# A change to a kernel

A Trainium2 kernel in Tile for eight cores. Each change is traced through the code before it is run; then its result is given, and at the end why.

## The inputs

From the reference program:

~~~python
kernel_name = 'mk_perceiver_d1_seqx_r2_522e7c'
~~~

The reference program's inputs, by name, type and shape, before any split over the cores:

~~~text
x: bfloat16 [1, 256, 512]
ctx_1024: bfloat16 [1, 25088, 512]
L0_xattn_Wq: bfloat16 [512, 512]
L0_xattn_Wk: bfloat16 [512, 512]
L0_xattn_Wv: bfloat16 [512, 512]
L0_xattn_gq: bfloat16 [32]
L0_xattn_bq: bfloat16 [32]
L0_xattn_gk: bfloat16 [32]
L0_xattn_bk: bfloat16 [32]
L0_xattn_Wp: bfloat16 [512, 512]
L0_xattn_bp: bfloat16 [512]
L0_attn_qkv_w: bfloat16 [512, 1536]
L0_attn_qkv_b: bfloat16 [1536]
L0_attn_out_w: bfloat16 [512, 512]
L0_attn_out_b: bfloat16 [512]
L0_ffn_ln_g: bfloat16 [512]
L0_ffn_ln_b: bfloat16 [512]
L0_ffn_router_w: bfloat16 [512, 8]
L0_ffn_up_W: bfloat16 [8, 512, 2048]
L0_ffn_up_b: bfloat16 [8, 2048]
L0_ffn_down_W: bfloat16 [8, 2048, 512]
L0_ffn_down_b: bfloat16 [8, 512]
L0_ffn_spec0_W: bfloat16 [2, 2048, 2048]
L0_ffn_spec0_b: bfloat16 [2, 2048]
L0_ffn_ln0_g: bfloat16 [2, 2048]
L0_ffn_ln0_b: bfloat16 [2, 2048]
L0_ffn_spec1a_W: bfloat16 [2, 2048, 1024]
L0_ffn_spec1a_b: bfloat16 [2, 1024]
L0_ffn_spec1b_W: bfloat16 [2, 1024, 2048]
L0_ffn_spec1b_b: bfloat16 [2, 2048]
L0_ffn_ln1_g: bfloat16 [2, 2048]
L0_ffn_ln1_b: bfloat16 [2, 2048]
L0_ffn_spec2_W: bfloat16 [2, 2048, 2048]
L0_ffn_spec2_b: bfloat16 [2, 2048]
~~~

## The kernel

This version passes the check below. Parts that the changes do not touch are left out, as marked.

~~~python
from contextlib import ExitStack
import ml_dtypes
import numpy as np
import concourse.bass as bass
from concourse import mybir
BF = mybir.dt.bfloat16
F32 = mybir.dt.float32
I32 = mybir.dt.int32
ACT = mybir.ActivationFunctionType
OP = mybir.AluOpType
ALL = ("core_a", "core_b", "hbm")
GRP = [list(range(8))]
AX = mybir.AxisListType.X
def input_shard_spec():
    p = "L0_ffn_"
    s = {"ctx_1024": (None, ALL, None)}
    s[p + "up_W"] = (None, None, ALL)
    s[p + "up_b"] = (None, ALL)
    s[p + "down_W"] = (None, ALL, None)
    for n in ("spec0_W", "spec1a_W", "spec1b_W", "spec2_W"):
        s[p + n] = (None, None, ALL)
    for n in ("spec0_b", "ln0_g", "ln0_b", "spec1a_b", "spec1b_b", "ln1_g", "ln1_b", "spec2_b"):
        s[p + n] = (None, ALL)
    return s
def kernel(tc, ins, outs):
    nc = tc.nc
    V, S, P, G, D = nc.vector, nc.scalar, nc.tensor, nc.gpsimd, nc.sync
    pid = nc.sync.partition_id()
    f = lambda n: ins["L0_ffn_" + n]
    xa = lambda n: ins["L0_xattn_" + n]
    la = lambda n: ins["L0_attn_" + n]
    x, ctx, out = ins["x"], ins["ctx_1024"], outs[0]
    cen = np.zeros((128, 128), np.float32)
    for g in range(4):
        cen[32 * g:32 * g + 32, 32 * g:32 * g + 32] = np.eye(32) - 1 / 32
    msk = np.zeros((8, 128, 2, 32), np.float32)
    for c in range(8):
        for r in range(8):
            for h in range(2):
                for p in range(16):
                    msk[c, r * 16 + p, h] = (r * 32 + h * 16 + p) <= (c * 32 + np.arange(32))
    cst = np.concatenate([np.eye(128, dtype=np.float32), cen], 1).astype(ml_dtypes.bfloat16)
    cst_d = nc.inline_tensor(cst, name="cst_c")
    msk_d = nc.inline_tensor(msk.astype(ml_dtypes.bfloat16), name="msk_c")
    idf_d = nc.inline_tensor(np.eye(128, dtype=np.float32), name="idf_c")
    es = ExitStack()
    with es:
# ... lines 48 to 245 stand in the diff
                            ("lng", f("ln_g").rearrange("(a p) -> a p", p=128)),
                            ("lnb", f("ln_b").rearrange("(a p) -> a p", p=128)),
# ... lines 248 to 290 stand in the diff
            with tc.collective(replica_groups=GRP, shared_outs=[d for d, _, _ in pairs], sems=1) as cc:
                (r,) = cc.sems
                tot = 0
                for d, s, pat in pairs:
                    kw = dict(sizes=pat[1]) if pat[1] else {}
                    kw[kind] = pat[0]
                    tot += cc.remote_dma_broadcast_einops(d, s, remote_sem=r, **kw)
                cc.wait_inc(r, tot, acquire=[d for d, _, _ in pairs])
        AG = ("R p f -> S p R f", None)
        A2A = ("R p S f -> S p R f", None)
        PT_ = ExitStack()
        B = PT_.enter_context(tc.sbuf_pool(name="s2", bufs=1))
        PT = PT_.enter_context(tc.psum_pool(name="ps2", bufs=1))
        oall = B.tile([128, 8, 128], BF, name="oall")
        bcast([(oall[:], osb[:].rearrange("p s j q -> p s (j q)"), A2A)], "rearrange")
        def pt(name, tag="pt", shape=(128, 4, 32), dt=F32, bufs=2):
            return PT.tile(list(shape), dt, name=name, tag=tag, bufs=bufs)
        def reduce8(src, name):
            ps = pt(name)
            for r in range(8):
                P.matmul(ps[:].rearrange("p j q -> p (j q)"), lhsT=ident, rhs=src[:, r], start=r == 0, stop=r == 7)
            return ps
        ps = reduce8(oall, "osum")
        oT = B.tile([128, 4, 32], BF, name="oT")
        V.tensor_copy(oT[:], ps[:])
        def proj(w, n, src, name, off=0):
            ps = pt(name, tag="pj", shape=(128, n, 32), bufs=1)
            for o in range(n):
                for c in range(4):
                    P.matmul(ps[:, o], lhsT=w[:, c, off + o * 128:off + o * 128 + 128], rhs=src[:, c],
                             start=o == 0 and c == 0, stop=c == 3, skip_group_check=True)
            return ps
        ps = proj(wpT, 4, oT, "wp")
        x1 = B.tile([128, 4, 32], F32, name="x1")
        V.tensor_tensor(out=x1[:], in0=ps[:], in1=xTp[:], op=OP.add)
        def lnT(src, name):
            ps = pt(name + "m", shape=(128, 32))
            for c in range(4):
                P.matmul(ps[:], lhsT=onesf[:], rhs=src[:, c], start=c == 0, stop=c == 3)
            d = B.tile([128, 4, 32], F32, name=name + "d")
            V.tensor_tensor(out=d[:], in0=src[:], in1=ps[:].unsqueeze(1).to_broadcast([128, 4, 32]), op=OP.subtract)
            q = B.tile([128, 4, 32], F32, name=name + "q")
            V.tensor_mul(q[:], d[:], d[:])
            ps = pt(name + "v", shape=(128, 32))
            for c in range(4):
                P.matmul(ps[:], lhsT=onesf[:], rhs=q[:, c], start=c == 0, stop=c == 3)
            ve = B.tile([128, 32], F32, name=name + "ve")
            V.tensor_scalar(ve[:], ps[:], 1e-5, None, OP.add)
            r = B.tile([128, 32], F32, name=name + "r")
            rsqrt(B, ve[:], r[:], [128, 32], 3, name + "n")
            return d, r, ve
        def bc4(a):
            return a.unsqueeze(1).to_broadcast([128, 4, 32])
        d1, r1, _ = lnT(x1, "l1")
        xl = B.tile([128, 4, 32], BF, name="xl")
        V.tensor_tensor(out=xl[:], in0=d1[:], in1=bc4(r1[:]), op=OP.mult)
        ps = proj(qkvw, 8, xl, "qk")
        z = B.tile([128, 8, 32], F32, name="z")
        V.tensor_tensor(out=z[:], in0=ps[:], in1=col("qkb", 0, 8).unsqueeze(2).to_broadcast([128, 8, 32]), op=OP.add)
        vps = pt("vps", tag="vps", shape=(32, 512), bufs=1)
        for c in range(4):
            P.matmul(vps[:], lhsT=xl[:, c], rhs=qkvw[:, c, 1024:], start=c == 0, stop=False)
        P.matmul(vps[:], lhsT=ones[:1, :32], rhs=vb[:], start=False, stop=True)
        va = B.tile([32, 16, 33], BF, name="va")
        V.memset(va[:, :, 32:], 1.0)
        S.copy(va[:, :, :32], vps[:].rearrange("p (h d) -> p h d", d=32))
        zn = B.tile([128, 8, 32], F32, name="zn")
        V.tensor_scalar(zn[:], z[:], 0.0, None, OP.min)
        ze = B.tile([128, 8, 32], F32, name="ze")
        S.activation(ze[:], zn[:], ACT.Exp)
        S.activation(dum[:], ze[0:1, 0, 0:1], ACT.Gelu)
        qk = B.tile([128, 8, 32], BF, name="qk")
        V.scalar_tensor_tensor(qk[:].rearrange("p a b -> p (a b)"), z[:].rearrange("p a b -> p (a b)"), 0.0,
                               ze[:].rearrange("p a b -> p (a b)"), OP.max, OP.add)
        kall = B.tile([128, 8, 4, 32], BF, name="kall")
        vaug = B.tile([128, 2, 16, 33], BF, name="vaug")
        bcast([(kall[:].rearrange("p r j q -> p r (j q)"), qk[:, 4:].rearrange("p j q -> p (j q)"), AG),
               (vaug[:].rearrange("p h a b -> p h (a b)"), va[:].rearrange("p a b -> p (a b)"),
                ("R (h p) f -> S (R p) h f", {"h": 2}))], "repeat")
        kst = B.tile([128, 4, 2, 8, 16], BF, name="kst")
        for j in range(4):
            (V.tensor_copy if j % 2 else S.copy)(kst[:, j].rearrange("p h r k -> p r h k"),
                                                 kall[:, :, j].rearrange("p r (h k) -> p r h k", h=2))
        sc = pt("sc", tag="sc", shape=(128, 4, 2, 4, 2, 32), bufs=1)
        scs = B.tile([128, 4, 4, 2, 32], BF, name="scs")
        av = pt("av", tag="vps", shape=(128, 4, 33), bufs=1)
        for g in range(4):
            for j in range(4):
                for h in range(2):
                    P.matmul(sc[:, g, 0, j, h], lhsT=kst[32 * g:32 * g + 32, j, h].rearrange("p r k -> p (r k)"),
                             rhs=qk[32 * g:32 * g + 32, j], start=True, stop=True, tile_position=(32 * g, 0))
        for g in range(4):
            V.tensor_tensor(out=scs[:, g], in0=sc[:, g, 0], in1=mask[:].unsqueeze(1).to_broadcast([128, 4, 2, 32]), op=OP.mult)
        for g in range(4):
            for j in range(4):
                for h in range(2):
                    P.matmul(av[32 * g:32 * g + 32, j], lhsT=scs[:, g, j, h], rhs=vaug[:, h, 4 * j + g],
                             start=j == 0 and h == 0, stop=h == 1, tile_position=(0, 32 * g), skip_group_check=True)
        nr = B.tile([128, 4, 1], F32, name="nr")
        V.tensor_scalar(nr[:], av[:, :, 32:], 1e-6, None, OP.add)
        V.reciprocal(nr[:], nr[:])
        ao = B.tile([128, 4, 32], BF, name="ao")
        V.tensor_tensor(out=ao[:], in0=av[:, :, :32], in1=nr[:].to_broadcast([128, 4, 32]), op=OP.mult)
        aT = B.tile([128, 4, 32], BF, name="aT")
        V.transpose(aT[:].rearrange("p j q -> p (j q)"), ao[:].rearrange("p j q -> p (j q)"))
        ps = proj(outw, 4, aT, "ow")
        x2 = B.tile([128, 4, 32], F32, name="x2")
        V.tensor_tensor(out=x2[:], in0=ps[:], in1=x1[:], op=OP.add)
        V.tensor_tensor(out=x2[:], in0=x2[:], in1=col("ob", 0, 4).unsqueeze(2).to_broadcast([128, 4, 32]), op=OP.add)
        d2, r2, ve2 = lnT(x2, "l2")
        hid = B.tile([128, 4, 32], F32, name="hid")
        V.tensor_tensor(out=hid[:], in0=d2[:], in1=bc4(r2[:]), op=OP.mult)
        vh = B.tile([128, 32], F32, name="vh")
        V.tensor_scalar(vh[:], ve2[:], -1e-5, None, OP.add)
        V.tensor_mul(vh[:], vh[:], r2[:])
        V.tensor_mul(vh[:], vh[:], r2[:])
        V.tensor_scalar(vh[:], vh[:], 1e-5, None, OP.add)
        rh = B.tile([128, 32], F32, name="rh")
        rsqrt(B, vh[:], rh[:], [128, 32], 3, "l3")
        nxf = B.tile([128, 4, 32], F32, name="nxf")
        V.tensor_tensor(out=nxf[:], in0=hid[:], in1=bc4(rh[:]), op=OP.mult)
        V.tensor_tensor(out=nxf[:], in0=nxf[:], in1=col("lng", 0, 4).unsqueeze(2).to_broadcast([128, 4, 32]), op=OP.mult)
        nx = B.tile([128, 4, 32], BF, name="nx")
        V.tensor_tensor(out=nx[:], in0=nxf[:], in1=col("lnb", 0, 4).unsqueeze(2).to_broadcast([128, 4, 32]), op=OP.add)
        xh = W.tile([128, 4, 32], F32, name="xh")
        G.tensor_tensor(out=xh[:], in0=x2[:], in1=hid[:], op=OP.add)
        nxa = W.tile([128, 8, 4, 32], BF, name="nxa")
        bcast([(nxa[:].rearrange("p r j q -> p r (j q)"), nx[:].rearrange("p j q -> p (j q)"), AG)], "repeat")
        lg = pt("lg", shape=(32, 8))
        for c in range(4):
            P.matmul(lg[:], lhsT=nx[:, c], rhs=rw[:, c], start=c == 0, stop=c == 3)
# ... lines 422 to 424 left out
        V.max(out=m8[:], in_=lgs[:])
        mid = B.tile([32, 1], F32, name="mid")
        V.tensor_tensor(out=mid[:], in0=m8[:, 0:1], in1=m8[:, 1:2], op=OP.add)
        V.tensor_scalar(mid[:], mid[:], 0.5, None, OP.mult)
        ld = B.tile([32, 8], F32, name="ld")
        V.tensor_scalar(ld[:], lgs[:], mid[:], None, OP.subtract)
        S.activation(ld[:], ld[:], ACT.Tanh)
        V.tensor_scalar(ld[:], ld[:], 0.5, 0.5, OP.mult, OP.add)
# ... lines 433 to 435 left out
        V.tensor_tensor(out=wt[:], in0=wm[:], in1=ld[:], op=OP.mult)
        ps = pt("wb", shape=(128, 8, 32))
        for e in range(8):
            P.matmul(ps[:, e], lhsT=wt[:, e:e + 1].to_broadcast([32, 128]), rhs=ident[:32, :32], start=True, stop=True,
                     skip_group_check=True)
# ... lines 441 to 444 left out
        ps = pt("wtp", shape=(8, 32), dt=BF)
        P.transpose(ps[:], wt[:], ident[:32, :32])
        wT = W.tile([8, 32], BF, name="wT")
        V.tensor_copy(wT[:], ps[:])
        PT_.close()
        B = es.enter_context(tc.sbuf_pool(name="s3", bufs=1))
        PF = es.enter_context(tc.psum_pool(name="ps3", bufs=1))
        yp = PF.tile([128, 4, 256], F32, name="yp")
        def fz(name, shape=(128, 2, 256), dt=F32, tag="z", bufs=2):
            return PF.tile(list(shape), dt, name=name, tag=tag, bufs=bufs)
        def up(e, dst):
            ps = fz("up", tag="z")
            for i in range(2):
                for c in range(4):
                    P.matmul(ps[:, i], lhsT=mw["up"][:, e, c, i * 128:i * 128 + 128], rhs=nxa[:, :, c, :],
                             start=i == 0 and c == 0, stop=c == 3, skip_group_check=True)
            for i in range(2):
                S.activation(dst[:, i], ps[:, i], ACT.Gelu, bias=col("up_b", 2 * e + i))
        ydone = [0]
        def down(e, h2):
            hw = B.tile([128, 2, 256], BF, name="hw%d" % e, tag="hw", bufs=2)
            for i in range(2):
                V.tensor_tensor(out=hw[:, i].rearrange("p (r q) -> p r q", r=8), in0=h2[:, i].rearrange("p (r q) -> p r q", r=8),
                                in1=wB[:, :, e], op=OP.mult)
            for o in range(4):
                for i in range(2):
                    P.matmul(yp[:, o], lhsT=mw["down"][:, e, i, o * 128:o * 128 + 128], rhs=hw[:, i],
                             start=ydone[0] == 0 and i == 0 and o % 2 == 0, stop=False, skip_group_check=True)
            ydone[0] += 1
        def ag(src, name, tag, shape, bufs):
            dst = B.tile(shape, BF, name=name, tag=tag, bufs=bufs)
            bcast([(dst[:].rearrange("p r i q -> p r (i q)") if len(shape) == 4 else dst[:],
                    src[:].rearrange("p i q -> p (i q)") if len(shape) == 4 else src[:], AG)], "repeat")
            return dst
# ... lines 479 to 481 left out
        for e in (1, 5, 0, 4, 2, 6):
            h = own("h1_%d" % e, "h1")
            up(e, h)
            H[e] = ag(h, "H%d" % e, "H", [128, 8, 2, 256], 4)
        for e in (3, 7):
            h = own("h2_%d" % e)
            up(e, h)
            down(e, h)
        def spec(w, Hs, nk):
            ps = fz("sp", tag="z")
            for i in range(2):
                for k in range(nk):
                    P.matmul(ps[:, i], lhsT=w[:, k, i * 128:i * 128 + 128], rhs=Hs(k), start=i == 0 and k == 0, stop=k == nk - 1,
                             skip_group_check=True)
            return ps
        def ln_stats(ps, b, name):
            zz = B.tile([128, 2, 2, 256], BF, name="zz" + name, tag="zz", bufs=4)
            for i in range(2):
                S.activation(zz[:, 0, i], ps[:, i], ACT.Identity, bias=col(*b(i)))
            V.tensor_mul(zz[:, 1], zz[:, 0], zz[:, 0])
            sp_ = fz("st", (128, 2, 2), tag="m")
            for t in range(2):
                for k in range(2):
                    for i in range(2):
                        P.matmul(sp_[:, t, k:k + 1], lhsT=zz[:, k, i, t * 128:t * 128 + 128], rhs=ones[:, :1],
                                 start=t == 0 and k == 0 and i == 0, stop=i == 1, skip_group_check=True)
# ... lines 508 to 510 left out
        def ln_apply(zz, st, name):
# ... lines 512 to 514 left out
            V.tensor_reduce(out=r[:].rearrange("p t k -> p (t k)"), in_=sa[:].rearrange("p r k -> p k r"), axis=AX, op=OP.add)
            V.tensor_scalar(r[:], r[:], 1 / 2048, None, OP.mult)
            vr = B.tile([128, 2], F32, name="vr" + name, tag="vr", bufs=2)
            V.tensor_mul(vr[:], r[:, :, 0], r[:, :, 0])
            V.tensor_tensor(out=vr[:], in0=r[:, :, 1], in1=vr[:], op=OP.subtract)
            V.tensor_scalar(vr[:], vr[:], 0.0, 1e-5, OP.max, OP.add)
            ab = B.tile([128, 2, 2], F32, name="ab" + name, tag="ab", bufs=2)
            rsqrt(B, vr[:], ab[:, 0], [128, 2], 3, "lnr")
            V.tensor_mul(ab[:, 1], r[:, :, 0], ab[:, 0])
            ps = fz("lb", (128, 2, 2, 128), tag="m")
            for k in range(2):
                for t in range(2):
                    P.matmul(ps[:, k, t], lhsT=ab[:, k, t:t + 1].to_broadcast([128, 128]), rhs=idf[:], start=True, stop=True,
                             skip_group_check=True)
            zh = B.tile([128, 2, 256], BF, name="zh" + name, tag="zh", bufs=2)
            tm = B.tile([128, 2, 256], F32, name="tm" + name, tag="tm", bufs=2)
            V.tensor_tensor(out=tm[:], in0=zz[:, 0], in1=ps[:, 0].rearrange("p t q -> p (t q)").unsqueeze(1).to_broadcast([128, 2, 256]), op=OP.mult)
            V.tensor_tensor(out=zh[:], in0=tm[:], in1=ps[:, 1].rearrange("p t q -> p (t q)").unsqueeze(1).to_broadcast([128, 2, 256]), op=OP.subtract)
            return zh
        t1 = {}
        for n, e in enumerate((1, 5)):
            ps = fz("s1a", (128, 256), tag="z")
            for k in range(16):
                P.matmul(ps[:], lhsT=mw["spec1a"][:, n, k], rhs=H[e][:, k // 2, k % 2], start=k == 0, stop=k == 15)
            t = B.tile([128, 256], BF, name="t1_%d" % e, tag="t1", bufs=2)
            S.activation(t[:], ps[:], ACT.Gelu, bias=col("spec1a_b", n))
# ... lines 541 to 543 left out
        for n, e in enumerate((0, 4)):
            ps = spec(mw["spec0"][:, n], lambda k: H[e][:, k // 2, k % 2], 16)
            _, sts[e] = ln_stats(ps, lambda i: ("spec0_b", 2 * n + i), str(e))
        for n, e in enumerate((1, 5)):
            ps = spec(mw["spec1b"][:, n], lambda k: t1[e][:, k], 8)
            _, sts[e] = ln_stats(ps, lambda i: ("spec1b_b", 2 * n + i), str(e))
        zhs = {e: ln_apply(*sts[e], str(e)) for e in (0, 4, 1, 5)}
        for n, e in enumerate((2, 6)):
            ps = spec(mw["spec2"][:, n], lambda k: H[e][:, k // 2, k % 2], 16)
            h = own("h2_%d" % e)
            for i in range(2):
                S.activation(h[:, i], ps[:, i], ACT.Gelu, bias=col("spec2_b", 2 * n + i))
            down(e, h)
        for n, e in enumerate((0, 4)):
            h = own("h2_%d" % e)
            for i in range(2):
                S.activation(h[:, i], zhs[e][:, i], ACT.Gelu, bias=col("ln0_b", 2 * n + i), scale=col("ln0_g", 2 * n + i))
            down(e, h)
        for n, e in enumerate((1, 5)):
            h = own("h2_%d" % e)
            for i in range(2):
                V.tensor_scalar(h[:, i], zhs[e][:, i], col("ln1_g", 2 * n + i), col("ln1_b", 2 * n + i), OP.mult, OP.add)
            down(e, h)
        ysb = B.tile([128, 8, 4, 32], BF, name="ysb")
        for h, e in ((0, V.tensor_copy), (2, S.copy)):
# ... lines 569 to 571 left out
        ps = fz("ysum", (128, 4, 32), tag="m")
        for r in range(8):
            P.matmul(ps[:].rearrange("p j q -> p (j q)"), lhsT=ident, rhs=yall[:, r], start=r == 0, stop=r == 7)
        for o in range(4):
            P.matmul(ps[:, o], lhsT=dnb[:, o * 128:o * 128 + 128], rhs=wT[:], start=False, stop=True, skip_group_check=True)
        fin = B.tile([128, 4, 32], F32, name="fin")
        V.tensor_tensor(out=fin[:], in0=ps[:], in1=xh[:], op=OP.add)
        ps = fz("finT", (32, 4, 128), tag="m")
        for c in range(4):
            P.matmul(ps[:, c], lhsT=fin[:, c], rhs=idf[:], start=True, stop=True, skip_group_check=True)
# ... lines 582 to 585 left out
        D.dma_start(out=out[0].rearrange("(r p) c -> p r c", p=32), in_=fa[:])
~~~

## The check

Each version is built for the chip and then run in the instruction-level simulator with its race detector on. The run must end, and the outputs must be finite and agree with the reference within bounds. A version can fail by a data race, a semaphore race, a deadlock, NaN or inf, wrong values, a read of memory that it has not written, or a refusal by the build. The simulator fills memory that was never written with NaN and refuses most reads of bytes that still belong to an earlier tile. Tile gives a tile its slot at its first write; tiles of one tag take their slots in the order in which the code first writes them, while other ready work may be reordered; a deadlock over slots is found when the kernel is built.

## Change 1, to the kernel above

~~~diff
--- before.py
+++ after.py
@@ -48,198 +48,218 @@
         W = es.enter_context(tc.sbuf_pool(name="persist", bufs=1))
         def T(shape, dt=BF, name=None):
             return W.tile(shape, dt, name=name)
-        def rsqrt(pool, xin, yout, shape, iters, tag):
+        def rsqrt(pool, xin, yout, shape, iters, tag, flat=False):
             y = pool.tile(shape, F32, name=tag + "_y", tag=tag + "_y")
             t = pool.tile(shape, F32, name=tag + "_t", tag=tag + "_t")
-            V.tensor_scalar(y[:].bitcast(I32), xin.bitcast(I32), -0.5, float(0x5F3759DF), OP.mult, OP.add)
+            fl = (lambda a: a.rearrange("p a b -> p (a b)")) if flat else (lambda a: a)
+            xin, yout, y, t = fl(xin), fl(yout), fl(y[:]), fl(t[:])
+            V.tensor_scalar(y.bitcast(I32), xin.bitcast(I32), -0.5, float(0x5F3759DF), OP.mult, OP.add)
             for i in range(iters):
-                V.scalar_tensor_tensor(t[:], y[:], -0.5, y[:], OP.mult, OP.mult)
-                V.tensor_mul(t[:], t[:], xin)
-                V.scalar_tensor_tensor(yout if i == iters - 1 else y[:], t[:], 1.5, y[:], OP.add, OP.mult)
-        cstt = T([128, 256], name="cstt")
-        D.dma_start(out=cstt[:], in_=cst_d[:])
-        ident, cent = cstt[:, :128], cstt[:, 128:]
-        qbd = T([128, 16, 256], name="qbd")
-        G.memset(qbd[:], 0.0)
-        wkv = T([128, 4, 1024], name="wkv")
+                V.scalar_tensor_tensor(t, y, -0.5, y, OP.mult, OP.mult)
+                V.tensor_mul(t, t, xin)
+                V.scalar_tensor_tensor(yout if i == iters - 1 else y, t, 1.5, y, OP.add, OP.mult)
+        wkT, wvT = T([128, 4, 512], name="wkT"), T([128, 4, 512], name="wvT")
         wpT = T([128, 4, 512], name="wpT")
-        gcol = T([128, 4], F32, name="gcol")
+        qT = T([128, 4, 256], name="qT")
+        q3 = T([128, 4, 256], name="q3")
         ones = T([128, 128], name="ones")
-        V.memset(ones[:], 1.0)
         onesf = T([128, 128], F32, name="onesf")
-        V.memset(onesf[:], 1.0 / 512)
         xown = T([32, 512], name="xown")
         xTp = T([128, 4, 32], F32, name="xTp")
         cols = T([128, 80], F32, name="cols")
-        st1 = ExitStack()
-        A = st1.enter_context(tc.sbuf_pool(name="s1", bufs=1))
-        PS = st1.enter_context(tc.psum_pool(name="ps1", bufs=1))
-        xn_ = A.tile([128, 2, 512], BF, name="xnat")
-        S.dma_start(out=xn_[:], in_=x[0].rearrange("(t p) c -> p t c", p=128))
-        wnat = {}
-        for i, n in enumerate(("Wk", "Wq", "Wv", "Wp")):
-            wnat[n] = A.tile([128, 4, 512], BF, name="nat" + n, tag="wnat", bufs=2)
-        D.dma_start(out=wnat["Wk"][:], in_=xa("Wk").rearrange("(o p) c -> p o c", p=128))
-        S.dma_start(out=wnat["Wq"][:], in_=xa("Wq").rearrange("(o p) c -> p o c", p=128))
-        gr = A.tile([4, 4, 32], BF, name="gr")
-        for i, n in enumerate(("gq", "bq", "gk", "bk")):
-            S.dma_start(out=gr[i:i + 1], in_=xa(n).rearrange("(a b d) -> a b d", a=1, b=1).to_broadcast([1, 4, 32]))
-        cs = A.tile([128, 512], BF, name="cs")
-        G.memset(cs[:], 0.0)
-        D.dma_start(out=cs[:64], in_=ctx[0, 3072:3136])
-        D.dma_start(out=wnat["Wv"][:], in_=xa("Wv").rearrange("(o p) c -> p o c", p=128))
-        main = ctx[0, 0:3072].rearrange("(p t) c -> p t c", t=24)
-        cch = []
-        for c in range(6):
-            t = A.tile([128, 4, 512], BF, name="cch%d" % c, tag="cch", bufs=3)
-            cch.append(t)
-        def load_chunk(c):
-            D.dma_start(out=cch[c][:], in_=main[:, 4 * c:4 * c + 4])
-        load_chunk(0)
-        load_chunk(1)
-        D.dma_start(out=wnat["Wp"][:], in_=xa("Wp").rearrange("(o p) c -> p o c", p=128))
-        def mt(dt=F32, name="mt"):
-            return PS.tile([128, 512] if dt == F32 else [128, 4, 128], dt, name=name, tag="mt", bufs=2)
-        ev = [0]
-        def evac(o, i):
-            ev[0] += 1
-            if ev[0] % 2:
-                V.tensor_copy(o, i)
-            else:
-                S.copy(o, i)
-        gps = mt(BF, "gps")
-        P.transpose(gps[:, 0, :4], gr[:].rearrange("a b d -> a (b d)"), ident[:4, :4])
-        V.tensor_copy(gcol[:], gps[:, 0, :4])
-        gq, bq, gk, bk = [gcol[:, i:i + 1] for i in range(4)]
+        dum = T([1, 1], F32, name="dum")
+        cstt = T([128, 256], name="cstt")
+        ident, cent = cstt[:, :128], cstt[:, 128:]
+        gcol = T([128, 4], F32, name="gcol")
         gqs = T([128, 2], F32, name="gqs")
-        V.tensor_scalar(gqs[:], gcol[:, 0:2], 32 ** -0.5, None, OP.mult)
-        wqT = A.tile([128, 4, 512], BF, name="wqT")
-        def prep_w(nat, dst, r):
-            for c in range(4):
-                ps = mt()
-                for o in range(4):
-                    P.matmul(ps[:, o * 128:o * 128 + 128], lhsT=nat[:, o, c * 128:c * 128 + 128], rhs=r,
-                             start=True, stop=True)
-                evac(dst(c), ps[:])
-        prep_w(wnat["Wk"], lambda c: wkv[:, c, :512], cent)
-        xst = A.tile([128, 2, 6], F32, name="xst")
-        xmv = A.tile([128, 2, 2], F32, name="xmv")
-        for t in range(2):
-            V.bn_stats(out=xst[:, t], in_=xn_[:, t])
-            V.bn_aggr(out=xmv[:, t], in_=xst[:, t])
-        xve = A.tile([128, 2], F32, name="xve")
-        V.tensor_scalar(xve[:], xmv[:, :, 1], 1e-5, None, OP.add)
-        xrs = A.tile([128, 2], F32, name="xrs")
-        rsqrt(A, xve[:], xrs[:], [128, 2], 3, "rx")
-        xln = A.tile([128, 2, 512], BF, name="xln")
-        xlT = A.tile([128, 4, 256], BF, name="xlT")
-        for t in range(2):
-            V.tensor_scalar(xln[:, t], xn_[:, t], xmv[:, t, 0:1], xrs[:, t:t + 1], OP.subtract, OP.mult)
-            ps = mt(BF)
-            for c in range(4):
-                P.transpose(ps[:, c], xln[:, t, c * 128:c * 128 + 128], ident)
-            evac(xlT[:, :, t * 128:t * 128 + 128], ps[:])
-        prep_w(wnat["Wq"], lambda c: wqT[:, c], cent)
-        for t in range(2):
-            ps = mt()
-            for c in range(4):
-                P.matmul(ps[:], lhsT=xlT[:, c, t * 128:t * 128 + 128], rhs=wqT[:, c], start=c == 0, stop=c == 3)
-            qc = A.tile([128, 512], F32, name="qc", bufs=2)
-            V.tensor_copy(qc[:], ps[:])
-            qsq = A.tile([128, 512], F32, name="qsq", bufs=1)
-            V.tensor_mul(qsq[:], qc[:], qc[:])
-            qss = A.tile([128, 16], F32, name="qss", bufs=2)
-            V.tensor_reduce(out=qss[:], in_=qsq[:].rearrange("p (h d) -> p h d", d=32), axis=AX, op=OP.add)
-            V.tensor_scalar(qss[:], qss[:], 1 / 32, 1e-5, OP.mult, OP.add)
-            qrs = A.tile([128, 16], F32, name="qrs", bufs=2)
-            rsqrt(A, qss[:], qrs[:], [128, 16], 3, "rq")
-            qn = A.tile([128, 512], BF, name="qn", bufs=2)
-            V.tensor_tensor(out=qn[:].rearrange("p (h d) -> p h d", d=32), in0=qc[:].rearrange("p (h d) -> p h d", d=32),
-                            in1=qrs[:].unsqueeze(2).to_broadcast([128, 16, 32]), op=OP.mult)
-            ps = mt(BF)
-            for j in range(4):
-                P.transpose(ps[:, j], qn[:, j * 128:j * 128 + 128], ident)
-            for g in range(4):
-                r = slice(32 * g, 32 * g + 32)
-                dst = qbd[r].rearrange("p (j g) q -> p j g q", g=4)[:, :, g, t * 128:t * 128 + 128]
-                V.tensor_scalar(dst, ps[r], gqs[r, 0:1], gqs[r, 1:2], OP.mult, OP.add)
-        prep_w(wnat["Wv"], lambda c: wkv[:, c, 512:], ident)
-        OT = PS.tile([128, 4, 256], F32, name="OT")
-        def prep(src):
-            tp = mt(BF)
-            for c in range(4):
-                P.transpose(tp[:, c], src[:, c * 128:c * 128 + 128], ident)
-            cT = A.tile([128, 4, 128], BF, name="cT", bufs=3)
-            V.tensor_copy(cT[:], tp[:])
-            kp = mt()
-            for c in range(4):
-                P.matmul(kp[:], lhsT=cT[:, c], rhs=wkv[:, c, :512], start=c == 0, stop=c == 3)
-            kc = A.tile([128, 512], BF, name="kc", bufs=3)
-            V.tensor_copy(kc[:], kp[:])
-            vp = mt()
-            for c in range(4):
-                P.matmul(vp[:], lhsT=cT[:, c], rhs=wkv[:, c, 512:], start=c == 0, stop=c == 3)
-            vv = A.tile([128, 512], BF, name="vv", bufs=4)
-            V.tensor_copy(vv[:], vp[:])
-            sq = A.tile([128, 512], BF, name="sq", bufs=2)
-            G.tensor_mul(sq[:], kc[:], kc[:])
-            ss = A.tile([128, 16], F32, name="ss", bufs=2)
-            V.tensor_reduce(out=ss[:], in_=sq[:].rearrange("p (h d) -> p h d", d=32), axis=AX, op=OP.add)
-            V.tensor_scalar(ss[:], ss[:], 1 / 32, 1e-5, OP.mult, OP.add)
-            rs = A.tile([128, 16], BF, name="rs", bufs=2)
-            rsqrt(A, ss[:], rs[:], [128, 16], 2, "rk")
-            kn = A.tile([128, 512], BF, name="kn", bufs=2)
-            G.tensor_tensor(out=kn[:].rearrange("p (h d) -> p h d", d=32), in0=kc[:].rearrange("p (h d) -> p h d", d=32),
-                            in1=rs[:].unsqueeze(2).to_broadcast([128, 16, 32]), op=OP.mult)
-            tp = mt(BF)
-            for j in range(4):
-                P.transpose(tp[:, j], kn[:, j * 128:j * 128 + 128], ident)
-            kh = A.tile([128, 4, 128], BF, name="kh", bufs=3)
-            V.tensor_scalar(kh[:], tp[:], gk, bk, OP.mult, OP.add)
-            return kh, vv
-        first = [True]
-        def attn(kh, vv, last):
-            ats = []
-            for j in range(4):
-                sp = PS.tile([128, 2, 512], F32, name="sp", bufs=2)
-                for gp in range(2):
-                    P.matmul(sp[:, gp], lhsT=kh[:, j], rhs=qbd[:, 4 * j + 2 * gp:4 * j + 2 * gp + 2].rearrange("p a q -> p (a q)"),
-                             start=True, stop=True)
-                at = A.tile([128, 4, 256], BF, name="at", bufs=6)
-                S.activation(at[:].rearrange("p (a b) q -> p a (b q)", b=2), sp[:], ACT.Sigmoid)
-                ats.append(at)
-            for j in range(4):
-                for g in range(4):
-                    P.matmul(OT[32 * g:32 * g + 32, j], lhsT=vv[:, (4 * j + g) * 32:(4 * j + g) * 32 + 32], rhs=ats[j][:, g],
-                             start=first[0] and j % 2 == 0, stop=last, tile_position=(0, 32 * g), skip_group_check=True)
-            first[0] = False
-        LA = 2
-        srcs = [cs[:]] + [cch[c][:, t] for c in range(6) for t in range(4)]
-        ready = [prep(srcs[i]) for i in range(LA)]
-        mw = {}
-        def load_moe():
-            mw["up"] = T([128, 8, 4, 256], name="up")
-            for e in range(8):
-                D.dma_start(out=mw["up"][:, e], in_=f("up_W")[e].rearrange("(c p) n -> p c n", p=128))
-            for n, k, w in (("spec1a", 16, 128), ("spec0", 16, 256), ("spec2", 16, 256), ("spec1b", 8, 256)):
-                mw[n] = T([128, 2, k, w], name=n)
-                for e in range(2):
-                    D.dma_start(out=mw[n][:, e], in_=f(n + "_W")[e].rearrange("(k p) n -> p k n", p=128))
-            mw["down"] = T([128, 8, 2, 512], name="down")
-            for e in range(8):
-                D.dma_start(out=mw["down"][:, e], in_=f("down_W")[e].rearrange("(i p) n -> p i n", p=128))
         qkvw = T([128, 4, 1536], name="qkvw")
         outw = T([128, 4, 512], name="outw")
         rw = T([128, 4, 8], name="rw")
         dnb = T([8, 512], name="dnb")
         vb = T([1, 512], name="vb")
-        rows = A.tile([80, 128], BF, name="rows")
         mask = T([128, 2, 32], name="mask")
         idf = T([128, 128], F32, name="idf")
+        osb = T([128, 8, 4, 32], name="osb")
+        mw = {n: T([128, 8 if n in ("up", "down") else 2, k, w], name=n) for n, k, w in
+              (("up", 4, 256), ("spec1a", 16, 128), ("spec0", 16, 256), ("spec1b", 8, 256), ("spec2", 16, 256), ("down", 2, 512))}
         R = {}
+        st1 = ExitStack()
+        st1.enter_context(tc.manual_schedule(engines={mybir.EngineType.PE, mybir.EngineType.DVE, mybir.EngineType.Pool,
+                                                      mybir.EngineType.Activation, mybir.EngineType.SP}))
+        A = st1.enter_context(tc.sbuf_pool(name="s1", bufs=1))
+        ps0 = ExitStack()
+        P0 = ps0.enter_context(tc.psum_pool(name="ps0", bufs=1))
+        xn_ = A.tile([128, 2, 512], BF, name="xnat")
+        wk_n = A.tile([128, 4, 512], BF, name="wk_n")
+        wq_n = A.tile([128, 4, 512], BF, name="wq_n")
+        gr = A.tile([4, 4, 32], BF, name="gr")
+        rows = A.tile([80, 128], BF, name="rows")
+        cT = [A.tile([128, 4, 512], BF, name="cT%d" % c, tag="cT", bufs=3) for c in range(6)]
+        cTs = A.tile([128, 4, 128], BF, name="cTs")
+        V.memset(ones[:], 1.0)
+        S.activation(dum[:], ones[0:1, 0:1], ACT.Sigmoid)
+        S.dma_start(out=cstt[:], in_=cst_d[:])
+        S.dma_start(out=xn_[:], in_=x[0].rearrange("(t p) c -> p t c", p=128))
+        D.dma_start(out=wq_n[:], in_=xa("Wq").rearrange("(o p) c -> p o c", p=128))
+        D.dma_start(out=wk_n[:], in_=xa("Wk").rearrange("(o p) c -> p o c", p=128))
+        def load_chunk(c):
+            D.dma_start_transpose(out=cT[c][:], in_=ctx[0, 512 * c:512 * c + 512])
+        load_chunk(0)
+        D.dma_start_transpose(out=wvT[:], in_=xa("Wv")[:])
+        load_chunk(1)
+        for i, n in enumerate(("gq", "bq", "gk", "bk")):
+            S.dma_start(out=gr[i:i + 1], in_=xa(n).rearrange("(a b d) -> a b d", a=1, b=1).to_broadcast([1, 4, 32]))
+        V.memset(onesf[:], 1.0 / 512)
+        G.memset(q3[:], 0.0)
+        G.memset(cTs[:], 0.0)
+        def mt(dt=F32, name="mt"):
+            return P0.tile([128, 512] if dt == F32 else [128, 4, 128], dt, name=name, tag="mt", bufs=8)
+        wqT = A.tile([128, 4, 512], BF, name="wqT")
+        def prep_w(nat, dst):
+            for c in range(4):
+                ps = mt()
+                for o in range(4):
+                    P.matmul(ps[:, o * 128:o * 128 + 128], lhsT=nat[:, o, c * 128:c * 128 + 128], rhs=cent, start=True, stop=True)
+                (V.tensor_copy if c % 2 else S.copy)(dst[:, c], ps[:])
+        xst = A.tile([128, 2, 6], F32, name="xst")
+        xmv = A.tile([128, 2, 2], F32, name="xmv")
+        xln = A.tile([128, 2, 512], BF, name="xln")
+        xlT = A.tile([128, 4, 256], BF, name="xlT")
+        for t in range(2):
+            V.bn_stats(out=xst[:, t], in_=xn_[:, t])
+        for t in range(2):
+            V.bn_aggr(out=xmv[:, t], in_=xst[:, t])
+        for t in range(2):
+            V.tensor_scalar(xln[:, t], xn_[:, t], xmv[:, t, 0:1], None, OP.subtract)
+        prep_w(wq_n, wqT)
+        for t in range(2):
+            ps = mt(BF)
+            for c in range(4):
+                P.transpose(ps[:, c], xln[:, t, c * 128:c * 128 + 128], ident)
+            V.tensor_copy(xlT[:, :, t * 128:t * 128 + 128], ps[:])
+        ss4 = A.tile([128, 4, 16], F32, name="ss4")
+        sq4 = A.tile([128, 4, 512], BF, name="sq4")
+        r4 = A.tile([128, 4, 16], F32, name="r4")
+        n4 = A.tile([128, 4, 512], BF, name="n4")
+        p4 = []
+        for t in range(2):
+            ps = mt()
+            for c in range(4):
+                P.matmul(ps[:], lhsT=xlT[:, c, t * 128:t * 128 + 128], rhs=wqT[:, c], start=c == 0, stop=c == 3)
+            S.activation(sq4[:, t], ps[:], ACT.Square)
+            p4.append(ps)
+        prep_w(wk_n, wkT)
+        def cTile(t):
+            return cTs[:] if t == 24 else cT[t // 4][:, :, (t % 4) * 128:(t % 4) * 128 + 128]
+        for t in range(2):
+            ps = mt()
+            for c in range(4):
+                P.matmul(ps[:], lhsT=cTile(t)[:, c], rhs=wkT[:, c], start=c == 0, stop=c == 3)
+            S.activation(sq4[:, 2 + t], ps[:], ACT.Square)
+            p4.append(ps)
+        h32 = lambda a: a.rearrange("p (h d) -> p h d", d=32)
+        xve = A.tile([128, 2], F32, name="xve")
+        V.tensor_scalar(xve[:], xmv[:, :, 1], 1e-5, 1e-5, OP.add, OP.mult)
+        for h in range(2):
+            V.tensor_reduce(out=ss4[:, 2 * h:2 * h + 2], in_=sq4[:, 2 * h:2 * h + 2].rearrange("p t (h d) -> p t h d", d=32), axis=AX, op=OP.add)
+        for t in range(2):
+            V.tensor_scalar(ss4[:, t], ss4[:, t], 1 / 32, xve[:, t:t + 1], OP.mult, OP.add)
+        V.tensor_scalar(ss4[:, 2:], ss4[:, 2:], 1 / 32, 1e-5, OP.mult, OP.add)
+        rsqrt(A, ss4[:], r4[:], [128, 4, 16], 2, "r4", flat=True)
+        for t in range(4):
+            V.tensor_tensor(out=h32(n4[:, t]), in0=h32(p4[t][:]), in1=r4[:, t].unsqueeze(2).to_broadcast([128, 16, 32]), op=OP.mult)
+        gps = mt(BF, "gps")
+        P.transpose(gps[:, 0, :4], gr[:].rearrange("a b d -> a (b d)"), ident[:4, :4])
+        V.tensor_copy(gcol[:], gps[:, 0, :4])
+        V.tensor_scalar(gqs[:], gcol[:, 0:2], 32 ** -0.5, None, OP.mult)
+        gk, bk = gcol[:, 2:3], gcol[:, 3:4]
+        kh_t, v_t, kc_t = {}, {}, {}
+        def khtile(t):
+            kh_t[t] = A.tile([128, 4, 128], BF, name="kh%d" % t, tag="kh", bufs=5)
+            return kh_t[t]
+        for t in range(4):
+            ps = mt(BF)
+            for j in range(4):
+                P.transpose(ps[:, j], n4[:, t, j * 128:j * 128 + 128], ident)
+            if t < 2:
+                V.tensor_scalar(qT[:, :, t * 128:t * 128 + 128], ps[:], gqs[:, 0:1], gqs[:, 1:2], OP.mult, OP.add)
+                S.copy(q3[96:128, :, t * 128:t * 128 + 128], qT[96:128, :, t * 128:t * 128 + 128])
+            else:
+                V.tensor_scalar(khtile(t - 2)[:], ps[:], gk, bk, OP.mult, OP.add)
+        ps0.close()
+        PS = st1.enter_context(tc.psum_pool(name="ps1", bufs=1, reuse_waits="tile"))
+        SR = PS.tile([128, 5, 512], F32, name="SR")
+        OT = PS.tile([128, 4, 256], F32, name="OT")
+        def kv(t, w, name):
+            ps = PS.tile([128, 512], F32, name="kvp", tag="kvp", bufs=1)
+            for c in range(4):
+                P.matmul(ps[:], lhsT=cTile(t)[:, c], rhs=w[:, c], start=c == 0, stop=c == 3)
+            o = A.tile([128, 512], BF, name=name, tag=name, bufs=4 if name == "vv" else 6)
+            V.tensor_copy(o[:], ps[:])
+            return o
+        def k_step(t):
+            kc_t[t] = kv(t, wkT, "kc")
+            sq = A.tile([128, 512], BF, name="sq%d" % t, tag="sq", bufs=3)
+            G.tensor_mul(sq[:], kc_t[t][:], kc_t[t][:])
+            return sq
+        def v_step(t):
+            v_t[t] = kv(t, wvT, "vv")
+        def k_red(sq, ss, i):
+            V.tensor_reduce(out=ss[:, i], in_=h32(sq[:]), axis=AX, op=OP.add)
+        def newton_ops(ss, rs, n):
+            y = A.tile([128, n, 16], F32, name="ny", tag="ny", bufs=2)
+            u = A.tile([128, n, 16], F32, name="nu", tag="nu", bufs=2)
+            fl = lambda a: a.rearrange("p a b -> p (a b)")
+            x_, y_, u_ = fl(ss[:]), fl(y[:]), fl(u[:])
+            ops = [lambda: V.tensor_scalar(x_, x_, 1 / 32, 1e-5, OP.mult, OP.add),
+                   lambda: V.tensor_scalar(y_.bitcast(I32), x_.bitcast(I32), -0.5, float(0x5F3759DF), OP.mult, OP.add)]
+            for i in range(2):
+                ops += [lambda: V.scalar_tensor_tensor(u_, y_, -0.5, y_, OP.mult, OP.mult),
+                        lambda: V.tensor_mul(u_, u_, x_),
+                        lambda i=i: V.scalar_tensor_tensor(fl(rs[:]) if i else y_, u_, 1.5, y_, OP.add, OP.mult)]
+            return ops
+        def k_norm(t, rs, i):
+            kn = A.tile([128, 512], BF, name="kn%d" % t, tag="kn", bufs=3)
+            G.tensor_tensor(out=h32(kn[:]), in0=h32(kc_t[t][:]), in1=rs[:, i].unsqueeze(2).to_broadcast([128, 16, 32]), op=OP.mult)
+            kr = A.tile([128, 4, 128], BF, name="kr%d" % t, tag="kr", bufs=4)
+            D.dma_start_transpose(out=kr[:], in_=kn[:])
+            return kr
+        def k_fin(t, kr):
+            V.tensor_scalar(khtile(t)[:], kr[:], gk, bk, OP.mult, OP.add)
+        pos = [0]
+        ats = {}
+        def s_row(h):
+            t, jp = divmod(h, 2)
+            pos[0] = (4 * h) % 5
+            for jj in range(2):
+                for g in range(3):
+                    b, j = (pos[0] + g) % 5, 2 * jp + jj
+                    P.matmul(SR[:, b, jj * 256:jj * 256 + 256], lhsT=kh_t[t][32 * g:32 * g + 32, j], rhs=qT[32 * g:32 * g + 32, j],
+                             start=True, stop=True, tile_position=(32 * g, 0))
+        def s_full(h):
+            t, jp = divmod(h, 2)
+            b = (pos[0] + 3) % 5
+            for jj in range(2):
+                P.matmul(SR[:, b, jj * 256:jj * 256 + 256], lhsT=kh_t[t][:, 2 * jp + jj], rhs=q3[:, 2 * jp + jj], start=True, stop=True)
+        def sig(h):
+            at = ats[h] = A.tile([128, 4, 512], BF, name="at%d" % h, tag="at", bufs=4)
+            g = 0
+            while g < 4:
+                b = (pos[0] + g) % 5
+                n = 2 if (g == 0 and b + 1 < 5) or (g == 1 and pos[0] == 4) else 1
+                S.activation(at[:, g:g + n], SR[:, b:b + n], ACT.Sigmoid)
+                g += n
+        def av(h):
+            t, jp = divmod(h, 2)
+            for jj in range(2):
+                for g in range(4):
+                    j = 2 * jp + jj
+                    P.matmul(OT[32 * g:32 * g + 32, j], lhsT=v_t[t][:, (4 * j + g) * 32:(4 * j + g) * 32 + 32],
+                             rhs=ats[h][:, g, jj * 256:jj * 256 + 256], start=t == 0 and jj == 0, stop=t == 24,
+                             tile_position=(0, 32 * g), skip_group_check=True)
         def load_rest():
-            D.dma_start(out=xown[:], in_=x[0, bass.ds(pid * 32, 32), :])
             n = 0
+            yield lambda: D.dma_start(out=xown[:], in_=x[0, bass.ds(pid * 32, 32), :])
             for key, ap in (("bp", xa("bp").rearrange("(a p) -> a p", p=128)),
                             ("qkb", la("qkv_b")[0:1024].rearrange("(a p) -> a p", p=128)),
                             ("ob", la("out_b").rearrange("(a p) -> a p", p=128)),
@@ -248,43 +268,120 @@
                             *[(k, f(k).rearrange("e (i p) -> (e i) p", p=128)) for k in
                               ("up_b", "spec0_b", "ln0_g", "ln0_b", "spec1a_b", "spec1b_b", "ln1_g", "ln1_b", "spec2_b")]):
                 m = ap.shape[0]
-                D.dma_start(out=rows[n:n + m], in_=ap)
+                yield lambda n=n, m=m, ap=ap: D.dma_start(out=rows[n:n + m], in_=ap)
                 R[key] = n
                 n += m
             R["n"] = n
-            D.dma_start(out=vb[:], in_=la("qkv_b")[1024:1536].rearrange("(a c) -> a c", a=1))
-            D.dma_start(out=mask[:], in_=msk_d[bass.ds(pid, 1)].rearrange("a p h q -> (a p) h q"))
-            D.dma_start(out=idf[:], in_=idf_d[:])
-            D.dma_start(out=rw[:], in_=f("router_w").rearrange("(c p) e -> p c e", p=128))
-            D.dma_start(out=dnb[:], in_=f("down_b")[:])
-            D.dma_start(out=qkvw[:], in_=la("qkv_w").rearrange("(c p) n -> p c n", p=128))
-            D.dma_start(out=outw[:], in_=la("out_w").rearrange("(c p) n -> p c n", p=128))
-        for i in range(25):
-            attn(*ready[i], i == 24)
-            if i % 4 == 0 and i // 4 + 2 < 6:
-                load_chunk(i // 4 + 2)
-            if i == 2:
-                load_rest()
-            if i == 4:
-                load_moe()
-            if i + LA < 25:
-                ready.append(prep(srcs[i + LA]))
-            if i == 10:
-                prep_w(wnat["Wp"], lambda c: wpT[:, c], ident)
-                ps = mt(BF, "rowps")
+            yield lambda: D.dma_start(out=vb[:], in_=la("qkv_b")[1024:1536].rearrange("(a c) -> a c", a=1))
+            yield lambda: D.dma_start(out=mask[:], in_=msk_d[bass.ds(pid, 1)].rearrange("a p h q -> (a p) h q"))
+            yield lambda: D.dma_start(out=idf[:], in_=idf_d[:])
+            yield lambda: D.dma_start(out=rw[:], in_=f("router_w").rearrange("(c p) e -> p c e", p=128))
+            yield lambda: D.dma_start(out=dnb[:], in_=f("down_b")[:])
+            yield lambda: D.dma_start_transpose(out=wpT[:], in_=xa("Wp")[:])
+            for h in range(2):
+                yield lambda h=h: D.dma_start(out=qkvw[:, 2 * h:2 * h + 2], in_=la("qkv_w")[256 * h:256 * h + 256].rearrange("(c p) n -> p c n", p=128))
+            yield lambda: D.dma_start(out=outw[:], in_=la("out_w").rearrange("(c p) n -> p c n", p=128))
+            for e in range(0, 8, 2):
+                yield lambda e=e: D.dma_start(out=mw["up"][:, e], in_=f("up_W")[e].rearrange("(c p) n -> p c n", p=128))
+                yield lambda e=e: D.dma_start(out=mw["up"][:, e + 1], in_=f("up_W")[e + 1].rearrange("(c p) n -> p c n", p=128))
+            for n, h in (("spec1a", 1), ("spec0", 2), ("spec1b", 1), ("spec2", 2)):
+                k = mw[n].shape[2] // h
+                for e in range(2):
+                    for i in range(h):
+                        yield lambda n=n, e=e, i=i, k=k: D.dma_start(out=mw[n][:, e, i * k:i * k + k], in_=f(n + "_W")[e, i * k * 128:(i + 1) * k * 128].rearrange("(k p) n -> p k n", p=128))
+            for e in range(8):
+                yield lambda e=e: D.dma_start(out=mw["down"][:, e], in_=f("down_W")[e].rearrange("(i p) n -> p i n", p=128))
+        loads = list(load_rest())
+        li = [0]
+        def next_load(n=1):
+            for _ in range(n):
+                if li[0] < len(loads):
+                    loads[li[0]]()
+                    li[0] += 1
+        LA = 6
+        v_step(0)
+        v_step(1)
+        D.dma_start_transpose(out=cTs[:, :, :64], in_=ctx[0, 3072:3136])
+        pend = {}
+        sqs = {}
+        def pair_tiles(a):
+            return [t for t in (a, a + 1) if t < 25]
+        for a in (2, 4):
+            for t in pair_tiles(a):
+                sqs[t] = k_step(t)
+            ss = A.tile([128, 2, 16], F32, name="ss%d" % a, tag="ss", bufs=2)
+            for i, t in enumerate(pair_tiles(a)):
+                k_red(sqs[t], ss, i)
+            rs = A.tile([128, 2, 16], BF, name="rs%d" % a, tag="rs", bufs=2)
+            for o in newton_ops(ss, rs, 2):
+                o()
+            for i, t in enumerate(pair_tiles(a)):
+                k_fin_kr = k_norm(t, rs, i)
+                pend[t] = k_fin_kr
+        nops, ss_cur, prevp = [], None, None
+        fin_q = [2, 3, 4, 5]
+        for h in range(50):
+            t, jp = divmod(h, 2)
+            if h % 4 == 0:
+                if prevp is not None:
+                    rs_new = A.tile([128, 2, 16], BF, name="rsl%d" % h, tag="rs", bufs=2)
+                    nops = newton_ops(prevp[1], rs_new, 2)
+                    npair = (prevp[0], rs_new)
+                else:
+                    npair = None
+                a = t + LA
+                ss_cur = A.tile([128, 2, 16], F32, name="ssl%d" % h, tag="ss", bufs=2) if a < 25 else None
+                if ss_cur is not None and a == 24:
+                    V.memset(ss_cur[:], 32.0)
+            s_row(h)
+            if h >= 2:
+                av(h - 2)
+            s_full(h)
+            sig(h)
+            if h % 4 in (0, 1):
+                for o in nops[4 * (h % 4):4 * (h % 4) + 2]:
+                    o()
+            if jp == 0 and t + LA < 25:
+                sqs[t + LA] = k_step(t + LA)
+            if jp == 1 and t + 2 < 25:
+                v_step(t + 2)
+            if h % 4 in (0, 1):
+                for o in nops[4 * (h % 4) + 2:4 * (h % 4) + 4]:
+                    o()
+            if jp == 1 and t + LA < 25:
+                k_red(sqs[t + LA], ss_cur, t % 2)
+            if h % 4 in (2, 3) and npair is not None:
+                tt = npair[0] + h % 4 - 2
+                if tt < 25:
+                    pend[tt] = k_norm(tt, npair[1], h % 4 - 2)
+                    fin_q.append(tt)
+            if fin_q and (h < 4 or h % 4 in (0, 1)):
+                if fin_q[0] in pend and fin_q[0] <= t + 5:
+                    tt = fin_q.pop(0)
+                    k_fin(tt, pend[tt])
+            if h % 4 == 3:
+                prevp = (t - 1 + LA, ss_cur) if ss_cur is not None else None
+                nops = []
+                npair = None
+            if h % 8 == 1 and h // 8 + 2 < 6:
+                load_chunk(h // 8 + 2)
+            next_load(2 if h < 16 else 1 if h < 48 else 99)
+            if h == 24:
                 n = R["n"]
+                ps = PS.tile([128, 4, 128], BF, name="rowps", tag="kvp", bufs=1)
                 P.transpose(ps[:, 0, :n], rows[:n], ident[:n, :n])
                 V.tensor_copy(cols[:, :n], ps[:, 0, :n])
-                ps = mt(BF, "xops")
+            if h == 26:
+                ps = PS.tile([128, 4, 128], BF, name="xops", tag="kvp", bufs=1)
                 for c in range(4):
                     P.transpose(ps[:, c, :32], xown[:, c * 128:c * 128 + 128], ident[:32, :32])
                 V.tensor_tensor(out=xTp[:], in0=ps[:, :, :32], in1=cols[:, R["bp"]:R["bp"] + 4].unsqueeze(2).to_broadcast([128, 4, 32]), op=OP.add)
+        av(48)
+        av(49)
         def col(k, i=0, m=1):
             return cols[:, R[k] + i:R[k] + i + m]
-        osb = T([128, 8, 4, 32], name="osb")
         V.tensor_copy(osb[:, :, 0:2].rearrange("p s j q -> p j s q"), OT[:, 0:2].rearrange("p j (s q) -> p j s q", s=8))
         S.copy(osb[:, :, 2:4].rearrange("p s j q -> p j s q"), OT[:, 2:4].rearrange("p j (s q) -> p j s q", s=8))
-        dum = T([1, 1], F32, name="dum")
         S.activation(dum[:], osb[0:1, 0, 3, 0:1], ACT.Exp)
         st1.close()
         def bcast(pairs, kind):
~~~

### Trace

1. Hunks in diff order.
   - `rsqrt` gains `flat`.
   - `qbd`, `wkv` and the natural Wv/Wp tiles go; `wkT`, `wvT`, `qT` and `q3` arrive. `mw`, `osb` and `dum` are declared early.
   - `manual_schedule` covers five engines until `st1.close()`.
   - PSUM pool `ps0` (`mt`, 8 slots) is followed by `ps1` (`SR`, `OT`, `kvp`).
   - Q and first-K norms are batched in `ss4/sq4/r4/n4`.
   - The attention loop becomes 50 half-steps, with tags `kc` 6, `vv` 4, `sq` 3, `kn` 3, `kr` 4, `kh` 5, `at` 4, `ss`/`rs`/`ny`/`nu` 2.
   - `load_rest` becomes a generator of loads that `next_load` issues.

2. `rsqrt` with `flat=False` keeps `fl` as identity, so the later calls are unchanged. With `flat`, `[128,4,16]` is viewed as `[128,64]`. Both shapes are contiguous.

3. Does dropping the x scale change q? With q' from `xln = x - mean`, the scaled norm is q'/sqrt(mean q'^2 + eps(var+eps)). The code forms `xve = (var+1e-5)*1e-5` and adds it as the pointer scalar. The algebra agrees. Two Newton rounds instead of three leave an error far below bf16.

4. Layouts. `wkT` and `wqT` keep the `cent` product. `wvT[:]` from `xa("Wv")[:]` gives [in, c, out], which is the layout the old `prep_w(..., ident)` gave, and `wpT` likewise. Token order changes from `(p t)` to natural. The attention sums over tokens, and 6*512 + 64 still covers 3136. In tile 24 the 64 zero columns of `cTs` give v = 0, so their sigmoid weights add nothing.

5. PSUM. `ps0` is 8 banks. The `mt` order is wq 4, xlT 2, q 2, wk 4, k 2, gps 1, transposes 4. Only the four `p4` tiles live long, and all four are read by `n4` before the last transposes, so slots free in order. `ps1` is `SR` 5 + `OT` 4 KiB (2 banks) + `kvp` 1 = 8 banks, which fits.

6. Row tiles. The Trainium skill's PSUM page says that different row tiles must not write one bank at the same time. At h=0, pos=0: g=0,1,2 go to banks 0,1,2 and `s_full` to bank 3. At h=1, pos=4: banks 4,0,1, then 2. Bank 0 passes from row tile 0 to row tile 32, but `sig(0)` must read bank 0 in between, so the write waits. Within one h each bank gets one row tile. It closes.

7. `sig`: pos=0 gives groups (0,1),2,3. pos=4 gives bank 4 alone, then banks 0,1, then bank 2. pos=3 gives banks 3,4, then 0, 1. No slice exceeds 5, and `at` receives g=0..3 each time. Each bank is written by jj=0 and jj=1 with `start=True`. The second clears bits, not data, and nothing accumulates there.

8. `q3` is zero except partitions 96–127, filled by `S.copy` after `G.memset(q3[:], 0.0)`, so the full-height product selects head group 3. `qT` rows 32g serve groups 0..2.

9. `OT`: j=0,1 share one bank and j=2,3 the other. `start=t == 0 and jj == 0` fires at j=0 (av(0)) and j=2 (av(1)), first in that bank and quadrant. j=1 and j=3 find cleared bits and overwrite. `av(48)` and `av(49)` run after the loop, so all 25 tiles are summed.

10. K pipeline by hand. The prologue makes k2..k5. h=0,2: `k_step(6)`, `(7)`. h=1,3: `k_red` to indices 0,1. h=4,5: eight Newton ops as [0:2],[2:4],[4:6],[6:8]. h=6,7: `k_norm(6)`, `(7)`. h=8,9: `k_fin`. `s_row(12)` needs kh6, which is four steps later. kh2..5 are finished at h=0..3 and first used at h=4. The last: h=36 memsets `ss_cur` to 32, h=37 reduces tile 24, h=40,41 Newton, h=42 `k_norm(24)`, h=44 `k_fin(24)`, used at h=48. tt=25 is skipped by `if tt < 25`.

11. Could fixed order deadlock over slots? kh5 at h=3 takes kh0's slot (last read at h=1). kh6 at h=8 takes kh1's (h=3). vv4 at h=5 needs v0 free, last read in `av(1)` at h=3. kc8 at h=4 needs kc2, read by the prologue's `k_norm`. `at` h needs av(h-4), issued at h-2. kr6 at h=6 needs kr2, read at h=0. ssl8 at h=9 needs ssl0, last read at h=5. Every wait points backward in program order.

12. Chunks: chunk 3 at h=9 needs chunk 0, last read by `v_step(3)` at h=3; its first reader is `k_step(12)` at h=12. Chunk 4 at h=17 follows `v_step(7)` at h=11. Chunk 5 at h=25 precedes `k_step(20)` at h=28. All close.

13. Transpose streams: the DMA page warns that two transposing streams corrupt each other. Every `dma_start_transpose` is on `D`, one stream. Before `bcast`, `osb` depends on the finished attention, and transposes are kept apart from remote sends by the framework.

14. Loads: `list(load_rest())` fills `R` at once, and the lambdas bind n, m, ap by default arguments. There are 52 loads; 32 go by h=15 and the rest by h=35. `rows` entries are within the first 15, issued by h=7, before the transposes at h=24. `xTp` at h=26 reads `cols` written at h=24.

15. SBUF space, in bytes per partition. Persistent tiles declared before `s1`: K/V/P weights 12288, qT+q3 4096, `mw` 81920, qkvw 12288, outw 4096, osb 2048 and the small ones 5984, total about 122720. `s1`: xnat, wk_n and wq_n 10240; gr/rows 512; cT 12288; cTs 1024; wqT 4096; xln/xlT 4096; sq4+n4 8192; stat tiles and `r4` scratch about 1150; kh 5120; vv 4096; kc 6144; sq 3072; kn 3072; kr 4096; ny/nu/ss/rs about 900; at 16384; total about 84480. The sum is 207200, against about 212992 usable by the SBUF page.

16. Later `W` tiles: xh 512, nxa 2048, wT 64 and `wB` (about 4096 if bf16; its declaration is left out). If these were reserved while `s1` is open, the sum would be about 213920, some 900 over. They are first written after `st1.close()`, and a tile takes its slot at first write, so they need not coexist with `s1`. The pool's reservation rule is not printed, so this is a real residual risk.

17. Operands: GpSimd touches only SBUF (`kc`, `sq`, `kn`, memsets). Each vector op has at most one PSUM tensor. The DMA transposes are 2-byte, with 64 or more rows. Reductions write F32. No illegal form shows.

18. Weighing: no order, slot or value fault survives. The riskiest new access is the `SR` ring rewritten by other row tiles, closed by the `sig(h)` reads between. The remaining doubt is the space margin in step 16. A pass is forecast.

Verdict before the run: it passes the check (chance of passing: 66 in 100).

### Result

The version was refused by the build.

~~~text
ValueError: Not enough space for pool "s1" with 82.5 kb per partition, max_allocated=0 in MemoryType.SB. There was 81.4375 kb per partition left
Pool allocated at kernel.py:104
~~~

## Trying a fix

Step 16 found this: "persist" reserves its later tiles while "s1" is open. The message gives "s1" 82.5 kb (84480 bytes, step 15's total) against 81.4375 kb left (83392), so 1088 bytes are missing. Dropping one 4096-byte `at` slot supplies them.

~~~diff
--- before.py
+++ after.py
@@ -243,5 +243,5 @@
                 P.matmul(SR[:, b, jj * 256:jj * 256 + 256], lhsT=kh_t[t][:, 2 * jp + jj], rhs=q3[:, 2 * jp + jj], start=True, stop=True)
         def sig(h):
-            at = ats[h] = A.tile([128, 4, 512], BF, name="at%d" % h, tag="at", bufs=4)
+            at = ats[h] = A.tile([128, 4, 512], BF, name="at%d" % h, tag="at", bufs=3)
             g = 0
             while g < 4:
~~~

"s1" falls to 80384 bytes, 3008 below the space left. With three slots `sig(h)` needs the tile of h-3, whose last reader `av(h - 3)` is issued at half-step h-1, so the fixed order still points backward. Later pools gain room, since "persist" is smaller than before the change. The remaining risk is a fault the refusal hid, most likely in the DMA transposes or the manual order. Chance of passing: 75 in 100.

The patched version passed the check.

The run confirms that 4,096 bytes off `s1` end the refusal and that no hidden fault fails the check; the patched version was not run on a chip. The patch cures the space fault. It gives up one `at` slot, so `sig(h)` waits for `av(h - 3)`, not `av(h - 4)`. "Step 16 found this" is too strong: that step put the excess at "some 900 over" and kept it as a risk.

## Why change 1 failed

The message states that `s1` needs its whole size free when it is placed. Its figures also show that an outer pool that stays open keeps room for all its tiles, those written later included: 83,392 bytes left of about 212,800 means about 129,400 taken, against about 122,720 for the `persist` tiles declared before `s1`. Before the change, `persist` was 4,096 bytes larger, but the printed `s1` tiles came to only about 71,000 bytes, which left some 8,000 spare.

On a chip. The build refuses this version, so no program exists and nothing reaches a chip.

The trace in hindsight. Step 16 went wrong in its conclusion. It reached "about 213920, some 900 over" and then set the sum aside with "They are first written after `st1.close()`, and a tile takes its slot at first write, so they need not coexist with `s1`". Taking a slot within a pool was confused with reserving the pool's space.

The printed code shows `W` entered on `es`, ahead of `s1` and open to the end, while `xh`, `nxa` and `wT` are `W.tile` calls. Space kept for `W` through the life of `s1` must include them. Counting them, with `wB` likely at 4,096 bytes, gives the overflow, within about 160 bytes of the message. The declaration of `wB` is among the lines left out, and without it the sum would be about 209,800, which fits, so the size of `wB` is inferred.

Step 15's total for `s1` is right, but its comparison of 207,200 with the limit left out the late `W` tiles. Step 18 repeats the mistake by reducing the overflow to a doubt about the margin. The patched version passed, so no second fault was hidden from the check.

To carry over. When a change enlarges an inner SBUF pool, or an outer pool that stays open around it, add every tile of the outer pool (tiles of one tag only as that tag's `bufs` slots of its largest tile), including those written only after the inner one closes, to the inner pool's full size. If the total is over the limit, forecast a refusal, whatever the order of first writes.
